# A change to a kernel

A Trainium2 kernel in raw Bass. Each change is traced through the code before it is run; then its result is given, and at the end why.

## The inputs

From the reference program:

~~~python
kernel_name = 'mk_sandwich_d1_jaxref_r8_9dc564'
~~~

The reference program's inputs, by name, type and shape:

~~~text
L0_attn_x: float32 [8, 256, 128]
L0_attn_W_qkv: float32 [128, 384]
L0_attn_b_qkv: float32 [384]
L0_attn_W_out: float32 [128, 128]
L0_attn_b_out: float32 [128]
L0_attn_rel_bias: float32 [257, 16]
L0_ffn_w1_w: float32 [512, 128]
L0_ffn_w1_s: float32 [512]
L0_ffn_w2_w: float32 [512, 128]
L0_ffn_w2_s: float32 [512]
L0_ffn_h1_w: float32 [512, 512]
L0_ffn_h1_s: float32 [512]
L0_ffn_h2_w: float32 [512, 512]
L0_ffn_h2_s: float32 [512]
L0_ffn_w3_w: float32 [128, 512]
L0_ffn_w3_s: float32 [128]
~~~

## The kernel

This version passes the check below. Parts that the changes do not touch are left out, as marked.

~~~python
import concourse.bass as bass
from concourse import mybir
# ... lines 3 to 8 stand in the diff
H, DK = 16, 8
HID = 512
P = 128
EPS = 1e-5
TOK = B * S
NT = TOK // P
TPB = S // P
MAX_REL = 128
REL = 2 * MAX_REL + 1
WIN = P + S
EXT = WIN + P - 1
CH = 512
NCH = TOK // CH
TPC = CH // P
NK = HID // P
PAIRS = H // 2
GROUPS = H // 4
HALF = H // 2
PARTS = 4
KROWS = PARTS * DK
# ... lines 29 to 34 stand in the diff
    n = ap.shape[-1]
    return bass.AP(tensor=ap.tensor, offset=ap.offset + n - 1, ap=[list(ap.ap[0]), [-1, n]])
def reverse_rows(ap):
    (row, m), (_, n) = ap.ap[1], ap.ap[2]
    return bass.AP(tensor=ap.tensor, offset=ap.offset + n - 1, ap=[list(ap.ap[0]), [row, m], [-1, n]])
def build(nc, x, wq, wk, wv, bq, bk, bv, wo, bo, ext, ext_max, w1, s1, w2, s2, h1, h1s, h2, h2s, w3, w3s,
          ident_in, out):
    ctx = ExitStack()
    with ctx:
        def sb(name, shape, dt=F32):
            return ctx.enter_context(nc.sbuf_tensor(name, shape, dt))
        def sem(name):
            return ctx.enter_context(nc.semaphore(name))
        ident = sb("ident", [P, P])
        identr = sb("identr", [P, P], F32R)
        wq_sb = sb("wq_sb", [P, D])
        wk_sb = sb("wk_sb", [P, D])
        wv_sb = sb("wv_sb", [P, D])
        wo_sb = sb("wo_sb", [P, D])
# ... lines 54 to 60 stand in the diff
        rstd = sb("rstd", [P, TPC])
# ... lines 62 to 77 stand in the diff
        ring = sb("ring", [P, PRING * 4 * S])
        probs = ring[:, :].rearrange("p (a k j n) -> p a k j n", a=PRING, k=2, j=2)
        bias_raw = ring[:, 0:2 * 4 * WIN].rearrange("p (a h c) -> p a h c", a=2, h=4)
        oT = big[:, H * WIN:H * WIN + 2 * GROUPS * S].rearrange(
            "p (a g n) -> p a g n", a=2, g=GROUPS)
        qk_f = big[:, H * WIN:H * WIN + 2 * CH].rearrange("p (a n) -> p a n", a=2)
# ... lines 84 to 102 stand in the diff
        misc = ctx.enter_context(nc.psum_tensor("misc", [P, 512], F32))
        bank = [st[0][:, 0, :], st[0][:, 1, :], st[1][:, 0, :], st[1][:, 1, :],
                ms[0][:, :, :].rearrange("p a n -> p (a n)"), ms[1][:, :, :].rearrange("p a n -> p (a n)"),
                pv[:, :], misc[:, :]]
        HBANK = ((0, 1, 2, 3), (4, 5, 6, 3))
        q_dram = nc.dram_tensor("q_parts", (2, P, TOK), F32, kind="Internal").ap()
        k_dram = nc.dram_tensor("k_parts", (2, P, TOK), F32, kind="Internal").ap()
        x_in = sem("x_in")
# ... lines 111 to 117 stand in the diff
        bias_hi_set = sem("bias_hi_set")
        bias_lo_set = sem("bias_lo_set")
        dve_order = sem("dve_order")
        var_set = sem("var_set")
# ... lines 122 to 136 left out
        ms_read = sem("ms_read")
        mT_ready = sem("mT_ready")
        mrow_set = sem("mrow_set")
        st_ready = sem("st_ready")
        exp_done = sem("exp_done")
        pv_ready = sem("pv_ready")
        oT_set = sem("oT_set")
# ... lines 144 to 147 left out
        y_ready = sem("y_ready")
        y_read = sem("y_read")
        y_norm = sem("y_norm")
        x1_set = sem("x1_set")
# ... lines 152 to 179 stand in the diff
            for c in range(NCH):
                sp.dma_start(xs[:, c * TPC:(c + 1) * TPC, :], xv[:, c * TPC:(c + 1) * TPC, :]).then_inc(x_in, 16)
# ... lines 182 to 189 stand in the diff
            for g in range(4):
                if g >= 2:
                    sp.wait_ge(bias_hi_set, g - 1)
                    sp.wait_ge(bias_lo_set, g - 1)
                sp.dma_start(bias_raw[:, g % 2, :, :],
                             bass.AP(tensor=ext.tensor, offset=4 * g * EXT,
                                     ap=[[1, P], [EXT, 4], [1, WIN]])).then_inc(raw_in[g % 2], 16)
                if g == 1:
                    with sp.Fori(0, NCH) as c:
                        tok = bass.ds(c * CH, CH)
                        sp.wait_ge(qk_hi_set, c * 2 + 2)
                        sp.dma_start(q_dram[0, :, tok], qk_hi[:, 0, :].bitcast(F32)).then_inc(parts_out, 16)
                        sp.dma_start(k_dram[0, :, tok], qk_hi[:, 1, :].bitcast(F32)).then_inc(parts_out, 16)
                        sp.wait_ge(qk_lo_set, c * 2 + 2)
                        sp.dma_start(q_dram[1, :, tok], qk_lo[:, 0, :].bitcast(F32)).then_inc(parts_out, 16)
                        sp.dma_start(k_dram[1, :, tok], qk_lo[:, 1, :].bitcast(F32)).then_inc(parts_out, 16)
                    sp.wait_ge(parts_out, NCH * PARTS_OUT)
                    sp.wait_ge(const_set, 4)
            def load_rows(b, par, half):
                for c in range(PARTS):
                    r = 2 * 32 * half + DK * c
                    for rows, dram, part in ((q_rows, q_dram, c // 2), (k_rows, k_dram, c % 2)):
                        src = dram[part, 64 * half:64 * (half + 1), bass.ds(b * S, S)]
                        sp.dma_start(rows[r:r + DK, par, :, :].bitcast(F32),
                                     src.rearrange("(t d) n -> d t n", d=DK)).then_inc(rows_in[half][par], 16)
            def load_mrow(b, par, half):
                sp.wait_ge(mrow_set, b * 2 + 1 + half)
                r = 64 * half + KROWS
                sp.dma_start(q_rows[r:r + 1, par, :, :].bitcast(F32), mrow[:, half, :].bitcast(F32)).then_inc(mrow_in[half], 16)
# ... lines 219 to 222 left out
            def batch(b, par, more=True, ahead=True):
                load_mrow(b, par, 1)
                if ahead:
                    sp.wait_ge(st_ready, b * PAIRS + PAIRS // 2)
                    load_rows(b + 2, par, 0)
                if more:
                    load_mrow(b + 1, 1 - par, 0)
                if ahead:
                    sp.wait_ge(st_ready, b * PAIRS + PAIRS)
                    load_rows(b + 2, par, 1)
            with sp.Fori(0, (B - 2) // 2) as i:
                batch(i * 2, 0)
                batch(i * 2 + 1, 1)
# ... lines 236 to 245 stand in the diff
            sp.wait_ge(out_done, NCH * 16)
        @block.gpsimd
        def _(pool):
            nc.gpsimd.memset(mhalf[:, :], -0.5).then_inc(const_set, 1)
            pool.wait_ge(const_set, 1)
            nc.gpsimd.memset(vx[:, :, :, DK:VC], 1.0).then_inc(const_set, 1)
            for n, r in ((2, KROWS), (3, 64 + KROWS)):
                pool.wait_ge(const_set, n)
                nc.gpsimd.memset(k_rows[r:r + 1, :, :, :].bitcast(F32), 1.0).then_inc(const_set, 1)
            def inv_std(n, width):
                pool.wait_ge(var_set, n)
                nc.gpsimd.tensor_tensor(rstd[:, 0:width], mv[:, 0:width, 1], mhalf[:, 0:width],
                                        ALU.pow).then_inc(rstd_set, 1)
            pool.wait_ge(const_set, 4)
            with pool.Fori(0, NCH) as c:
                inv_std(c + 1, TPC)
            for g in range(4):
                pool.wait_ge(bias_hi_set, g + 1)
                nc.gpsimd.tensor_tensor(bias_lo[:, 4 * g:4 * g + 4, :], reverse_rows(bias_raw[:, g % 2, :, :]),
                                        bias_hi[:, 4 * g:4 * g + 4, :].bitcast(F32),
                                        ALU.subtract).then_inc(bias_lo_set, 1)
            pool.wait_ge(v_set, NCH)
            def keep_near(b, par):
                nc.gpsimd.tensor_copy(v_near[:, par, :, :, :],
                                      vx[:, bass.ds(b * TPB, TPB), :, :]).then_inc(v_near_set, 1)
            keep_near(0, 0)
            keep_near(1, 1)
            def batch(b, par):
                pool.wait_ge(pv_ready, b * GROUPS + GROUPS)
                keep_near(b + 2, par)
                inv_std(b * 2 + NCH + 1, TPB)
                inv_std(b * 2 + NCH + 2, TPB)
            with pool.Fori(0, (B - 2) // 2) as i:
                batch(i * 2, 0)
                batch(i * 2 + 1, 1)
# ... lines 281 to 286 stand in the diff
        def _(dve):
            nc.vector.memset(pv[:, :], 0.0).then_inc(psum_zeroed, 1)
            dve.wait_ge(qkv_w_in, 160)
            nc.vector.tensor_copy(identr[:, :], ident[:, :]).then_inc(identr_set, 1)
            held = [0]
            def hold(semaphore, value):
                dve.wait_ge(semaphore, value)
                if not isinstance(value, int):
                    held[0] += 1
                    nc.vector.memset(pad[0:1, held[0] % PADS:held[0] % PADS + 1], 0.0)
            def moments(src, tiles, base):
                for t in range(tiles):
                    last = nc.vector.bn_stats(stats[:, t, :], src(t))
                last.then_inc(dve_order, 1)
                hold(dve_order, base + 1)
                for t in range(tiles):
                    last = nc.vector.bn_aggr(mv[:, t, :], stats[:, t, :])
                last.then_inc(dve_order, 1)
                dve.wait_ge(dve_order, base + 2)
                nc.vector.tensor_scalar(mv[:, 0:tiles, 1], mv[:, 0:tiles, 1], EPS, None, ALU.add).then_inc(var_set, 1)
            def normalize(dst, src, t):
                return nc.vector.tensor_scalar(dst, src, mv[:, t, 0:1], rstd[:, t:t + 1], ALU.subtract, ALU.mult)
            scale = float(1.0 / DK ** 0.5)
            dve.wait_ge(x_in, NCH * 16)
            dve.wait_ge(const_set, 4)
            def chunk(c, first=False):
# ... lines 313 to 317 left out
                for t in range(TPC):
                    last = normalize(xn[:, t, :], tile(t), t)
# ... lines 320 to 342 left out
            def maxima(b, s):
                for it in range(TPB):
                    hold(ms_ready, b * (2 * PAIRS) + (2 * s + it + 1))
                    for k in range(2):
                        h = 2 * s + k
                        col = P - it * P
                        last = nc.vector.tensor_tensor_reduce(
# ... lines 350 to 353 left out
            def weigh(b, it):
                dve.wait_ge(o_ready, b * TPB + it + 1)
# ... lines 356 to 359 left out
                nc.vector.tensor_tensor(
                    on[:, it, :].rearrange("p (h d) -> p h d", h=H), heads[:, :, 0:DK],
                    rsum[:, :].rearrange("p (h o) -> p h o", o=1).broadcast_to((P, H, DK)),
                    ALU.mult).then_inc(on_set, 1)
            def attn_moments(b):
                dve.wait_ge(y_ready, b + 1)
                nc.vector.tensor_tensor(y[:, :, :], misc[:, 0:TPB * D].rearrange("p (t d) -> p t d", t=TPB),
                                        bo_bc[:, :].rearrange("p (o d) -> p o d", o=1).broadcast_to((P, TPB, D)),
                                        ALU.add).then_inc(y_read, 1)
                hold(y_read, b + 1)
                moments(lambda t: y[:, t, :], TPB, b * 6 + base + 2)
            def residual(b, tile):
                dve.wait_ge(rstd_set, b * 2 + NCH + 1)
                for t in range(TPB):
                    last = normalize(y[:, t, :], y[:, t, :], t)
                last.then_inc(y_norm, 1)
                dve.wait_ge(y_norm, b + 1)
                xb = xs[:, bass.ds(b * TPB, TPB), :] if not isinstance(b, int) else xs[:, TPB * b:TPB * b + TPB, :]
                nc.vector.tensor_tensor(xb, xb, y[:, :, :], ALU.add).then_inc(x1_set, 1)
                hold(x1_set, b + 1)
                moments(lambda t: xs[:, bass.ds(b * TPB + t, 1), :].rearrange("p o d -> p (o d)"), TPB,
                        b * 6 + base + 4)
            def second_norm(b):
                dve.wait_ge(rstd_set, b * 2 + NCH + 2)
                if not (isinstance(b, int) and b == 0):
                    dve.wait_ge(zT_ready, b)
# ... lines 386 to 395 stand in the diff
                        if s == 5:
# ... lines 397 to 432 stand in the diff
                    last = normalize(xn[:, t, :], xn[:, t, :], t)
                last.then_inc(y3_norm, 1)
# ... lines 435 to 443 stand in the diff
                act.wait_ge(xnT_ready, c + 1)
                if not first:
                    act.wait_ge(v_ready, c)
                nc.scalar.copy(xT[:, :], bank[0]).then_inc(xT_set, 1)
                if not first:
                    act.wait_ge(parts_out, c * PARTS_OUT)
                for i in range(2):
                    act.wait_ge(qk_f_set, c * 2 + (i + 1))
                    nc.scalar.copy(qk_hi[:, i, :], qk_f[:, i, :]).then_inc(qk_hi_set, 1)
            chunk(0, first=True)
            with act.Fori(1, NCH) as c:
                chunk(c)
            for g in range(4):
                act.wait_ge(raw_in[g % 2], 16 * (g // 2 + 1))
                nc.scalar.copy(bias_hi[:, 4 * g:4 * g + 4, :], reverse_rows(bias_raw[:, g % 2, :, :])).then_inc(bias_hi_set, 1)
            def minus_max(b, half):
# ... lines 460 to 462 left out
                nc.scalar.mul(mrow[:, half, :], misc[0:HALF, 0:S], -1.0).then_inc(mrow_set, 1)
            def probabilities(b, s, first=False):
                act.wait_ge(st_ready, b * PAIRS + (s + 1))
                if not (first and s < PRING):
                    act.wait_ge(pv_ready, b * GROUPS + ((s - PRING) // 2 + 1))
                nc.scalar.activation(probs[:, s % PRING, :, :, :].rearrange("p k j n -> p (k j n)"),
                                     st[s % 2][:, :, :].rearrange("p k n -> p (k n)"), ACT.Exp).then_inc(exp_done, 1)
            def keep_weighted(b, par, g):
                act.wait_ge(pv_ready, b * GROUPS + (g + 1))
                nc.scalar.copy(oT[:, par, g, :], pv[:, 0:S]).then_inc(oT_set, 1)
            def keep_onT(b):
                act.wait_ge(onT_ready, b + 1)
# ... lines 475 to 481 stand in the diff
                    if s == 1:
                        minus_max(b, 1)
                    if s == 4 and not first:
# ... lines 485 to 497 stand in the diff
                batch(i * 2 + 2, 0)
            batch(B - 1, 1, more=False)
# ... lines 500 to 522 stand in the diff
            pe.wait_ge(qkv_w_in, 160)
            def chunk(c, first=False):
                pe.wait_ge(xn_set, c + 1)
                if not first:
                    pe.wait_ge(xT_set, c)
                for t in range(TPC):
                    last = nc.tensor.transpose(bank[0][:, t * P:(t + 1) * P], xn[:, t, :], ident[:, :])
                last.then_inc(xnT_ready, 1)
# ... lines 531 to 533 left out
                mm(bank[1], wq_sb[:, :], xT[:, :], start=True, stop=True).then_inc(q_ready, 1)
                mm(bank[2], wk_sb[:, :], xT[:, :], start=True, stop=True).then_inc(k_ready, 1)
                if not first:
                    pe.wait_ge(v_set, c)
                for t in range(TPC):
                    last = mm(bank[3][:, t * P:(t + 1) * P], xT[:, t * P:(t + 1) * P], wv_sb[:, :],
                              start=True, stop=True)
                last.then_inc(v_ready, 1)
# ... lines 542 to 547 left out
            def max_scores(b, par, s, first=False):
                if s % (PAIRS // 2) == 0:
                    pe.wait_ge(rows_in[s // (PAIRS // 2)][par], b * (ROW_DMAS * 8) + ROW_DMAS * (16 - 8 * par))
                for it in range(TPB):
                    if not (first and s == 0):
                        pe.wait_ge(ms_read, b * (2 * PAIRS) + (2 * s + it - 1))
                    for k in range(2):
                        h = 2 * s + k
                        last = mm(ms[it][:, k, :], rows(q_rows, par, h, 0)[:, it * P:(it + 1) * P],
                                  rows(k_rows, par, h, 0), start=True, stop=True)
                    last.then_inc(ms_ready, 1)
            def maxima_T(b, half):
                pe.wait_ge(ms_read, b * (2 * PAIRS) + PAIRS * (half + 1))
                for it in range(TPB):
                    last = mm(misc[0:HALF, it * P:(it + 1) * P], mx[:, it, half * HALF:(half + 1) * HALF],
                              ident[:, :], start=True, stop=True)
                last.then_inc(mT_ready, 1)
            def scores(b, par, s, first=False):
# ... lines 566 to 569 left out
                for k in range(2):
# ... lines 571 to 574 left out
                    for j, jt in enumerate((1, 0)):
                        last = mm(o[:, j * S:(j + 1) * S], rows(k_rows, par, h, 1)[:, jt * P:(jt + 1) * P],
                                  rows(q_rows, par, h, 1), start=False, stop=(j == 1))
                last.then_inc(st_ready, 1)
            def weighted(b, par, g, first=False):
# ... lines 580 to 584 left out
                for j, jt in enumerate((1, 0)):
                    for r in range(4):
                        h = 4 * g + r
                        last = mm(pv[32 * r:32 * r + VC, 0:S], v_near[:, par, jt, h, :],
                                  probs[:, (2 * g + r // 2) % PRING, r % 2, j, :], start=(j == 0), stop=(j == 1))
                last.then_inc(pv_ready, 1)
            def back(b, par, it):
# ... lines 592 to 595 left out
                for g in range(GROUPS):
                    last = nc.tensor.transpose(misc[:, g * P:(g + 1) * P], oT[:, par, g, it * P:(it + 1) * P],
                                               ident[:, :])
                last.then_inc(o_ready, 1)
            def heads_T(b):
                pe.wait_ge(on_set, b * TPB + TPB)
                for it in range(TPB):
                    last = nc.tensor.transpose(misc[:, it * P:(it + 1) * P], on[:, it, :], ident[:, :])
                last.then_inc(onT_ready, 1)
            def project(b):
                pe.wait_ge(onT_set, b + 1)
                for it in range(TPB):
                    last = mm(misc[:, it * P:(it + 1) * P], onT[:, it * P:(it + 1) * P], wo_sb[:, :],
                              start=True, stop=True)
                last.then_inc(y_ready, 1)
            def norm_T(b):
                pe.wait_ge(z_set, b + 1)
                for it in range(TPB):
                    last = nc.tensor.transpose(misc[:, it * P:(it + 1) * P], z[:, it, :], ident[:, :])
                last.then_inc(zT_ready, 1)
            pe.wait_ge(qk_f_set, 2 * NCH)
            pe.wait_ge(v_set, NCH)
            for s in range(PAIRS):
# ... lines 619 to 622 left out
            pe.wait_ge(bias_lo_set, 4)
            pe.wait_ge(psum_zeroed, 1)
            def batch(b, par, first=False, more=True):
                for s in range(PAIRS):
# ... lines 627 to 637 stand in the diff
                    if s >= 2 and s % 2 == 0:
                        weighted(b, par, s // 2 - 1, first)
                    if s == 1 and not first:
                        pe.wait_ge(mrow_set, b * 2 + 2)
                        back(b - 1, 1 - par, 0)
                    if s == 2 and not first:
                        back(b - 1, 1 - par, 1)
                    if s == 3 and not first:
                        heads_T(b - 1)
                    if s == 4 and not first:
                        project(b - 1)
                    if s == 5 and more:
                        if first:
                            pe.wait_ge(mrow_set, 2)
# ... lines 652 to 693 stand in the diff
                            pe.wait_ge(a1_set, c * NK + (k - NK + 1))
# ... lines 695 to 731 stand in the diff
    import concourse.bacc as bacc
    from concourse.bass_utils import run_bass_kernel_spmd
    a = {k.removeprefix("L0_"): np.asarray(v) for k, v in inputs.items()}
    w = a["attn_W_qkv"]
    bqkv = a["attn_b_qkv"]
    rel = np.ascontiguousarray(a["attn_rel_bias"].T)
# ... lines 738 to 744 stand in the diff
        "bq": col(bqkv[0:D]), "bk": col(bqkv[D:2 * D]), "bv": bqkv[None, 2 * D:3 * D],
# ... lines 746 to 754 stand in the diff
    nc = bacc.Bacc("TRN2", target_bir_lowering=False, num_devices=1)
    args = [nc.dram_tensor(k, v.shape, mybir.dt.from_np(v.dtype), kind="ExternalInput").ap() for k, v in arrays.items()]
    out = nc.dram_tensor("out", (TOK, D), F32, kind="ExternalOutput").ap()
    build(nc, *args, out)
    r = run_bass_kernel_spmd(nc, [arrays], core_ids=[0])
    return r.results[0]["out"].reshape(B, S, D)
~~~

## The check

Each version is built for the chip and then run in the instruction-level simulator with its race detector on. The run must end, and the outputs must be finite and agree with the reference within bounds. A version can fail by a data race, a semaphore race, a deadlock, NaN or inf, wrong values, a read of memory that it has not written, or a refusal by the build. The simulator fills memory that was never written with NaN and refuses most reads of bytes that still belong to an earlier tile.

## Change 1, to the kernel above

~~~diff
--- before.py
+++ after.py
@@ -3,6 +3,8 @@
 from contextlib import ExitStack
 F32 = mybir.dt.float32
 F32R = mybir.dt.float32r
+I32 = mybir.dt.int32
+AX = mybir.AxisListType
 ALU = mybir.AluOpType
 ACT = mybir.ActivationFunctionType
 B, S, D = 8, 256, 128
@@ -29,6 +31,9 @@
 VC = DK + 1
 PADS = 128
 PRING = 4
+W1, W2, W_H1, W_H2, W3 = 0, HID, 2 * HID, 2 * HID + NK * HID, 2 * HID + 2 * NK * HID
+WCOLS = W3 + NK * D
+WPIECE = 512
 def windows(ap, start, step, count, width):
     return bass.AP(tensor=ap.tensor, offset=ap.offset + start, ap=[list(ap.ap[0]), [step, count], [1, width]])
 def reverse(ap):
@@ -54,7 +59,6 @@
         bq_sb = sb("bq_sb", [P, 2])
         bv_bc = sb("bv_bc", [P, D])
         bo_bc = sb("bo_bc", [P, D])
-        w3s_bc = sb("w3s_bc", [P, D])
         xs = sb("xs", [P, NT, D])
         stats = sb("stats", [P, TPC, 6])
         mv = sb("mv", [P, TPC, 2])
@@ -62,16 +66,23 @@
         mhalf = sb("mhalf", [P, TPC])
         xn = sb("xn", [P, TPC, D])
         xT = sb("xT", [P, CH])
-        qk_hi = sb("qk_hi", [P, 2, CH], F32R)
-        qk_lo = sb("qk_lo", [P, 2, CH], F32R)
-        q_rows = sb("q_rows", [P, 2, HALF, S], F32R)
-        k_rows = sb("k_rows", [P, 2, HALF, S], F32R)
+        z_parts = sb("z_parts", [P, 2, TOK], F32R)
+        qk_hi = z_parts[:, 0, 0:2 * CH].rearrange("p (i n) -> p i n", i=2)
+        qk_lo = z_parts[:, 1, 0:2 * CH].rearrange("p (i n) -> p i n", i=2)
+        room = sb("room", [P, 2 * H * WIN + 4 * HALF * S], F32R)
+        bias_hi = room[:, 0:H * WIN].rearrange("p (h c) -> p h c", h=H)
+        bias_lo = room[:, H * WIN:2 * H * WIN].rearrange("p (h c) -> p h c", h=H)
+        rows_at = 2 * H * WIN
+        q_rows = room[:, rows_at:rows_at + 2 * HALF * S].rearrange(
+            "p (a h n) -> p a h n", a=2, h=HALF)
+        k_rows = room[:, rows_at + 2 * HALF * S:rows_at + 4 * HALF * S].rearrange(
+            "p (a h n) -> p a h n", a=2, h=HALF)
+        g_parts = room[:, 0:2 * NK * TOK].rearrange("p (a k n) -> p a k n", a=2, k=NK)
+        a1_parts = room[:, 2 * NK * TOK:2 * NK * (TOK + CH)].rearrange("p (a k n) -> p a k n", a=2, k=NK)
         vx = sb("vx", [P, NT, H, VC])
         v_near = sb("v_near", [P, 2, TPB, H, VC])
         big = sb("big", [P, NK * TOK])
         bias_max = big[:, 0:H * WIN].rearrange("p (h c) -> p h c", h=H)
-        bias_hi = sb("bias_hi", [P, H, WIN], F32R)
-        bias_lo = sb("bias_lo", [P, H, WIN], F32R)
         pad = sb("pad", [P, PADS])
         mx = sb("mx", [P, TPB, H])
         mrow = sb("mrow", [HALF, 2, S], F32R)
@@ -84,19 +95,19 @@
         rsum = sb("rsum", [P, H])
         on = sb("on", [P, TPB, D])
         onT = sb("onT", [P, S])
-        y = sb("y", [P, TPB, D])
-        z = sb("z", [P, TPB, D])
-        zT = sb("zT", [P, TOK])
-        w1_sb = sb("w1_sb", [P, HID])
-        w2_sb = sb("w2_sb", [P, HID])
-        h1_sb = sb("h1_sb", [P, NK, HID])
-        h2_sb = sb("h2_sb", [P, NK, HID])
-        w3_sb = sb("w3_sb", [P, NK, D])
+        y_and_z = sb("y_and_z", [P, 2 * TPB * D])
+        y = y_and_z[:, 0:TPB * D].rearrange("p (t d) -> p t d", t=TPB)
+        z = y_and_z[:, TPB * D:2 * TPB * D].rearrange("p (t d) -> p t d", t=TPB)
+        w_hi = sb("w_hi", [P, WCOLS], F32R)
+        w_lo = big[:, 0:WCOLS]
+        w_low_max = sb("w_low_max", [P, WCOLS // WPIECE])
+        w_low_top = sb("w_low_top", [P, 1])
+        w_low_any = sb("w_low_any", [1, 1])
         hs = sb("hs", [P, 4, NK])
-        g0 = big[:, :].rearrange("p (k n) -> p k n", k=NK)
-        a1 = ring[:, 0:NK * CH].rearrange("p (k n) -> p k n", k=NK)
-        a2 = ring[:, NK * CH:2 * NK * CH].rearrange("p (k n) -> p k n", k=NK)
+        w3s_sb = sb("w3s_sb", [P, 1])
+        act_f = ring[:, 0:2 * NK * CH].rearrange("p (a k n) -> p a k n", a=2, k=NK)
         gate = sb("gate", [P, 2, CH])
+        y3T = y_and_z[:, 0:CH]
         st = [ctx.enter_context(nc.psum_tensor(f"st{i}", [P, 2, 2 * S], F32)) for i in range(2)]
         ms = [ctx.enter_context(nc.psum_tensor(f"ms{i}", [P, 2, S], F32)) for i in range(2)]
         pv = ctx.enter_context(nc.psum_tensor("pv", [P, 512], F32))
@@ -111,7 +122,8 @@
         qkv_w_in = sem("qkv_w_in")
         max_bias_in = sem("max_bias_in")
         raw_in = [sem(f"raw_in{i}") for i in range(2)]
-        ffn_w_in = sem("ffn_w_in")
+        scales_in = sem("scales_in")
+        ffn_w_in = [sem(f"ffn_w_in{i}") for i in range(5)]
         const_set = sem("const_set")
         psum_zeroed = sem("psum_zeroed")
         identr_set = sem("identr_set")
@@ -152,28 +164,47 @@
         v_near_set = sem("v_near_set")
         z_set = sem("z_set")
         zT_ready = sem("zT_ready")
-        zT_set = sem("zT_set")
+        z_hi_set = sem("z_hi_set")
+        z_lo_set = sem("z_lo_set")
+        w_hi_set = sem("w_hi_set")
+        w_lo_set = sem("w_lo_set")
+        w_low_max_set = sem("w_low_max_set")
+        w_low_top_set = sem("w_low_top_set")
+        w_low_row = sem("w_low_row")
+        w_low_any_set = sem("w_low_any_set")
         up_ready = sem("up_ready")
         silu_done = sem("silu_done")
-        g0_set = sem("g0_set")
+        gate_set = sem("gate_set")
+        g_hi_set = sem("g_hi_set")
+        g_lo_pool = sem("g_lo_pool")
+        g_lo_dve = sem("g_lo_dve")
         a1_ready = sem("a1_ready")
         a1_set = sem("a1_set")
+        a1_hi_set = sem("a1_hi_set")
+        a1_lo_set = sem("a1_lo_set")
         a2_ready = sem("a2_ready")
         a2_set = sem("a2_set")
+        a2_hi_set = sem("a2_hi_set")
+        a2_lo_set = sem("a2_lo_set")
         y3_ready = sem("y3_ready")
-        y3_read = sem("y3_read")
+        y3T_set = sem("y3T_set")
+        y3_back = sem("y3_back")
+        y3_set = sem("y3_set")
         y3_norm = sem("y3_norm")
         out_set = sem("out_set")
         out_done = sem("out_done")
         block = ctx.enter_context(nc.Block())
+        def layer_parts(c, i, k):
+            if i == 0:
+                return a1_parts[:, 0, k, :], a1_parts[:, 1, k, :]
+            tok = bass.ds(c * CH, CH)
+            return g_parts[:, 0, k, tok], g_parts[:, 1, k, tok]
         ROW_DMAS = 2 * PARTS
         PARTS_OUT = 4 * 16
-        def loop_batches(eng, batch):
-            batch(0, 0)
-            with eng.Fori(0, (B - 2) // 2) as i:
-                batch(i * 2 + 1, 1)
-                batch(i * 2 + 2, 0)
-            batch(B - 1, 1)
+        def matrix_of(piece):
+            return sum(piece * WPIECE >= at for at in (W2, W_H1, W_H2, W3))
+        WPIECES = WCOLS // WPIECE
+        PIECES_AT = ((), (0, 1), (), (2,), (3, 4), (5,), (6, 7), (8, 9, 10))
         @block.sync
         def _(sp):
             xv = x.rearrange("(t p) d -> p t d", p=P)
@@ -182,8 +213,7 @@
                 if c == 0:
                     for dst, src in ((ident, ident_in), (wq_sb, wq), (wk_sb, wk), (wv_sb, wv), (bq_sb[:, 0:1], bq),
                                      (bq_sb[:, 1:2], bk), (bv_bc, bv.broadcast_to((P, D))),
-                                     (wo_sb, wo), (bo_bc, bo.broadcast_to((P, D))),
-                                     (w3s_bc, w3s.broadcast_to((P, D)))):
+                                     (wo_sb, wo), (bo_bc, bo.broadcast_to((P, D))), (w3s_sb, w3s)):
                         sp.dma_start(dst[:, :], src).then_inc(qkv_w_in, 16)
             sp.dma_start(bias_max[:, :, :], bass.AP(tensor=ext_max.tensor, offset=0,
                                                     ap=[[1, P], [EXT, H], [1, WIN]])).then_inc(max_bias_in, 16)
@@ -236,10 +266,11 @@
             batch(B - 2, 0, ahead=False)
             batch(B - 1, 1, more=False, ahead=False)
             ov = out.rearrange("(t p) d -> p t d", p=P)
-            for dst, src in ((w1_sb[:, :], w1), (w2_sb[:, :], w2), (h1_sb[:, :, :], h1), (h2_sb[:, :, :], h2),
-                             (w3_sb[:, :, :], w3), (hs[:, 0, :], s1), (hs[:, 1, :], s2), (hs[:, 2, :], h1s),
-                             (hs[:, 3, :], h2s)):
-                sp.dma_start(dst, src).then_inc(ffn_w_in, 16)
+            for i, (dst, src) in enumerate(((hs[:, 0, :], s1), (hs[:, 1, :], s2), (hs[:, 2, :], h1s), (hs[:, 3, :], h2s))):
+                sp.dma_start(dst, src).then_inc(scales_in, 16)
+            sp.wait_ge(ms_read, B * 2 * PAIRS)
+            for i, (at, src) in enumerate(((W1, w1), (W2, w2), (W_H1, h1), (W_H2, h2), (W3, w3))):
+                sp.dma_start(w_lo[:, at:at + src.shape[-1]], src).then_inc(ffn_w_in[i], 16)
             with sp.Fori(0, NCH) as c:
                 sp.wait_ge(out_set, c + 1)
                 sp.dma_start(ov[:, bass.ds(c * TPC, TPC), :], xs[:, bass.ds(c * TPC, TPC), :]).then_inc(out_done, 16)
@@ -281,6 +312,12 @@
             for b in (B - 2, B - 1):
                 inv_std(b * 2 + NCH + 1, TPB)
                 inv_std(b * 2 + NCH + 2, TPB)
+            with pool.Fori(0, NCH) as c:
+                for k in range(0, NK, 2):
+                    pool.wait_ge(g_hi_set, c * NK + (k + 1))
+                    tok = bass.ds(c * CH, CH)
+                    nc.gpsimd.tensor_tensor(g_parts[:, 1, k, tok], act_f[:, 0, k, :],
+                                            g_parts[:, 0, k, tok].bitcast(F32), ALU.subtract).then_inc(g_lo_pool, 1)
             with pool.Fori(0, NCH) as c:
                 inv_std(c + NCH + 2 * B + 1, TPC)
         @block.vector
@@ -386,10 +423,26 @@
                 for t in range(TPB):
                     last = normalize(z[:, t, :], xs[:, bass.ds(b * TPB + t, 1), :].rearrange("p o d -> p (o d)"), t)
                 last.then_inc(z_set, 1)
+            def z_low(b):
+                dve.wait_ge(z_hi_set, b + 1)
+                tok = bass.ds(b * S, S)
+                nc.vector.tensor_tensor(z_parts[:, 1, tok], misc[:, 0:S], z_parts[:, 0, tok].bitcast(F32),
+                                        ALU.subtract).then_inc(z_lo_set, 1)
+            def weights_low(piece):
+                cols = slice(piece * WPIECE, (piece + 1) * WPIECE)
+                dve.wait_ge(w_hi_set, piece + 1)
+                nc.vector.tensor_tensor(w_lo[:, cols], w_lo[:, cols], w_hi[:, cols].bitcast(F32),
+                                        ALU.subtract).then_inc(w_lo_set, 1)
+                dve.wait_ge(w_lo_set, piece + 1)
+                nc.vector.tensor_reduce(w_low_max[:, piece:piece + 1], w_lo[:, cols], AX.X, ALU.max,
+                                        apply_absolute_value=True).then_inc(w_low_max_set, 1)
             for s in range(PAIRS):
                 maxima(0, s)
             def batch(b, par, post=True, more=True):
                 for s in range(PAIRS):
+                    if not more:
+                        for piece in PIECES_AT[s]:
+                            weights_low(piece)
                     if post:
                         if s in (2, 3):
                             weigh(b - 1, s - 2)
@@ -397,36 +450,59 @@
                             attn_moments(b - 1)
                         if s == 6:
                             residual(b - 1, None)
-                        if s == 7:
-                            second_norm(b - 1)
                     if more:
                         maxima(b + 1, s)
+                    if post and s == 6:
+                        second_norm(b - 1)
+                    if post and s == 7:
+                        z_low(b - 1)
             batch(0, 0, post=False)
             with dve.Fori(0, (B - 2) // 2) as i:
                 batch(i * 2 + 1, 1)
                 batch(i * 2 + 2, 0)
             batch(B - 1, 1, more=False)
+            dve.wait_ge(w_low_max_set, WPIECES)
+            nc.vector.tensor_reduce(w_low_top[:, :], w_low_max[:, :], AX.X, ALU.max).then_inc(w_low_top_set, 1)
             weigh(B - 1, 0)
             weigh(B - 1, 1)
             attn_moments(B - 1)
             residual(B - 1, None)
             second_norm(B - 1)
-            dve.wait_ge(ffn_w_in, 144)
-            with dve.Fori(0, NCH) as c:
+            z_low(B - 1)
+            dve.wait_ge(w_low_row, 1)
+            nc.vector.tensor_reduce(w_low_any[:, :], misc[0:1, S:S + P], AX.X, ALU.max).then_inc(w_low_any_set, 1)
+            dve.wait_ge(scales_in, 64)
+            def gates(c, first=False):
+                def low(k):
+                    dve.wait_ge(g_hi_set, c * NK + (k + 1))
+                    tok = bass.ds(c * CH, CH)
+                    nc.vector.tensor_tensor(g_parts[:, 1, k, tok], act_f[:, 0, k, :],
+                                            g_parts[:, 0, k, tok].bitcast(F32), ALU.subtract).then_inc(g_lo_dve, 1)
                 for k in range(NK):
                     dve.wait_ge(silu_done, c * NK + (k + 1))
+                    if not first:
+                        if k % 2 == 0:
+                            dve.wait_ge(g_lo_pool, c * (NK // 2) + (k // 2 - NK // 2 + 1))
+                        else:
+                            hold(g_lo_dve, c * (NK // 2) + (k // 2 - NK // 2 + 1))
                     nc.vector.scalar_tensor_tensor(
-                        out=g0[:, k, bass.ds(c * CH, CH)], in0=bank[2 * k + 1], scalar=hs[:, 1, k:k + 1],
-                        in1=gate[:, k % 2, :], op0=ALU.mult, op1=ALU.mult).then_inc(g0_set, 1)
+                        out=act_f[:, 0, k, :], in0=bank[2 * k + 1], scalar=hs[:, 1, k:k + 1],
+                        in1=gate[:, k % 2, :], op0=ALU.mult, op1=ALU.mult).then_inc(gate_set, 1)
+                    if k == 2:
+                        low(1)
+                low(3)
+            gates(0, first=True)
+            with dve.Fori(1, NCH) as c:
+                gates(c)
             base3 = base + 6 * B
-            def last_norm(c, first=False):
-                if not first:
-                    dve.wait_ge(out_set, c)
-                dve.wait_ge(y3_ready, c + 1)
-                nc.vector.tensor_tensor(xn[:, :, :], bank[7].rearrange("p (t d) -> p t d", t=TPC),
-                                        w3s_bc[:, :].rearrange("p (o d) -> p o d", o=1).broadcast_to((P, TPC, D)),
-                                        ALU.mult).then_inc(y3_read, 1)
-                hold(y3_read, c + 1)
+            def layer_low(c, i):
+                for k in range(NK):
+                    dve.wait_ge((a1_hi_set, a2_hi_set)[i], c * NK + (k + 1))
+                    hi, lo = layer_parts(c, i, k)
+                    nc.vector.tensor_tensor(lo, act_f[:, i, k, :], hi.bitcast(F32),
+                                            ALU.subtract).then_inc((a1_lo_set, a2_lo_set)[i], 1)
+            def last_norm(c):
+                dve.wait_ge(y3_set, c + 1)
                 moments(lambda t: xn[:, t, :], TPC, c * 2 + base3)
                 dve.wait_ge(rstd_set, c + (NCH + 2 * B + 1))
                 for t in range(TPC):
@@ -435,9 +511,13 @@
                 dve.wait_ge(y3_norm, c + 1)
                 xc = xs[:, bass.ds(c * TPC, TPC), :]
                 nc.vector.tensor_tensor(xc, xc, xn[:, :, :], ALU.add).then_inc(out_set, 1)
-            last_norm(0, first=True)
+            layer_low(0, 0)
+            layer_low(0, 1)
             with dve.Fori(1, NCH) as c:
-                last_norm(c)
+                layer_low(c, 0)
+                layer_low(c, 1)
+                last_norm(c - 1)
+            last_norm(NCH - 1)
         @block.scalar
         def _(act):
             def chunk(c, first=False):
@@ -475,7 +555,11 @@
                 nc.scalar.copy(onT[:, :], misc[:, 0:S]).then_inc(onT_set, 1)
             def keep_zT(b):
                 act.wait_ge(zT_ready, b + 1)
-                nc.scalar.copy(zT[:, bass.ds(b * S, S)], misc[:, 0:S]).then_inc(zT_set, 1)
+                nc.scalar.copy(z_parts[:, 0, bass.ds(b * S, S)], misc[:, 0:S]).then_inc(z_hi_set, 1)
+            def weights_high(piece):
+                act.wait_ge(ffn_w_in[matrix_of(piece)], 16)
+                cols = slice(piece * WPIECE, (piece + 1) * WPIECE)
+                nc.scalar.copy(w_hi[:, cols], w_lo[:, cols]).then_inc(w_hi_set, 1)
             minus_max(0, 0)
             def batch(b, par, first=False, more=True):
                 for s in range(PAIRS):
@@ -485,13 +569,16 @@
                         keep_onT(b - 1)
                     if s == 6 and more:
                         minus_max(b + 1, 0)
+                    if not more:
+                        for piece in PIECES_AT[s]:
+                            weights_high(piece)
+                    if s == 7 and not first:
+                        keep_zT(b - 1)
                     probabilities(b, s, first)
                     if s == 0 and not first:
                         keep_weighted(b - 1, 1 - par, GROUPS - 1)
                     if s >= 2 and s % 2 == 0:
                         keep_weighted(b, par, s // 2 - 1)
-                if not first:
-                    keep_zT(b - 1)
             batch(0, 0, first=True)
             with act.Fori(0, (B - 2) // 2) as i:
                 batch(i * 2 + 1, 1)
@@ -500,23 +587,57 @@
             keep_weighted(B - 1, 1, GROUPS - 1)
             keep_onT(B - 1)
             keep_zT(B - 1)
-            act.wait_ge(ffn_w_in, 144)
+            act.wait_ge(scales_in, 64)
             def gates(c, first=False):
+                def high(k):
+                    act.wait_ge(gate_set, c * NK + (k + 1))
+                    nc.scalar.copy(g_parts[:, 0, k, bass.ds(c * CH, CH)], act_f[:, 0, k, :]).then_inc(g_hi_set, 1)
                 for k in range(NK):
                     act.wait_ge(up_ready, c * NK + (k + 1))
                     if not (first and k < 2):
-                        act.wait_ge(g0_set, c * NK + (k - 1))
+                        act.wait_ge(gate_set, c * NK + (k - 1))
                     nc.scalar.activation(gate[:, k % 2, :], bank[2 * k], ACT.Silu,
                                          scale=hs[:, 0, k:k + 1]).then_inc(silu_done, 1)
+                    if k > 0:
+                        high(k - 1)
+                high(NK - 1)
             gates(0, first=True)
             with act.Fori(1, NCH) as c:
                 gates(c)
-            with act.Fori(0, NCH) as c:
-                for i, (ready, dst, done) in enumerate(((a1_ready, a1, a1_set), (a2_ready, a2, a2_set))):
-                    for k in range(NK):
-                        act.wait_ge(ready, c * NK + (k + 1))
-                        nc.scalar.activation(dst[:, k, :], bank[HBANK[i][k]], ACT.Gelu,
-                                             scale=hs[:, 2 + i, k:k + 1]).then_inc(done, 1)
+            def layer(c, i, first=False):
+                ready, done, hi_set, lo_set = ((a1_ready, a1_set, a1_hi_set, a1_lo_set),
+                                               (a2_ready, a2_set, a2_hi_set, a2_lo_set))[i]
+                for k in range(NK):
+                    act.wait_ge(ready, c * NK + (k + 1))
+                    if not first:
+                        act.wait_ge(lo_set, c * NK + (k - NK + 1))
+                    nc.scalar.activation(act_f[:, i, k, :], bank[HBANK[i][k]], ACT.Gelu,
+                                         scale=hs[:, 2 + i, k:k + 1]).then_inc(done, 1)
+                    act.wait_ge(done, c * NK + (k + 1))
+                    nc.scalar.copy(layer_parts(c, i, k)[0], act_f[:, i, k, :]).then_inc(hi_set, 1)
+            def keep_y3T(c):
+                act.wait_ge(y3_ready, c + 1)
+                nc.scalar.mul(y3T[:, :], bank[7], w3s_sb[:, 0:1]).then_inc(y3T_set, 1)
+            def keep_y3(c, first=False):
+                act.wait_ge(y3_back, c + 1)
+                if not first:
+                    act.wait_ge(out_set, c)
+                nc.scalar.copy(xn[:, :, :].rearrange("p t d -> p (t d)"), bank[7]).then_inc(y3_set, 1)
+            act.wait_ge(g_lo_pool, NCH * NK // 2)
+            act.wait_ge(g_lo_dve, NCH * NK // 2)
+            layer(0, 0, first=True)
+            layer(0, 1, first=True)
+            layer(1, 0)
+            keep_y3T(0)
+            layer(1, 1)
+            keep_y3(0, first=True)
+            with act.Fori(2, NCH) as c:
+                layer(c, 0)
+                keep_y3T(c - 1)
+                layer(c, 1)
+                keep_y3(c - 1)
+            keep_y3T(NCH - 1)
+            keep_y3(NCH - 1)
         @block.tensor
         def _(pe):
             mm = nc.tensor.matmul
@@ -627,11 +748,19 @@
                     if more:
                         max_scores(b + 1, 1 - par, s)
                     if s == 1:
+                        if not more:
+                            pe.wait_ge(z_lo_set, b - 1)
                         if first:
                             pe.wait_ge(mrow_set, 1)
                         else:
                             pe.wait_ge(oT_set, b * GROUPS)
                         maxima_T(b, 1)
+                    if s == 7 and not first:
+                        if more:
+                            pe.wait_ge(mrow_set, b * 2 + 3)
+                        else:
+                            pe.wait_ge(y_read, b)
+                        norm_T(b - 1)
                     scores(b, par, s, first)
                     if s == 0 and not first:
                         weighted(b - 1, 1 - par, GROUPS - 1)
@@ -652,42 +781,40 @@
                         else:
                             pe.wait_ge(y_read, b)
                         maxima_T(b + 1, 0)
-                    if s == 7 and not first:
-                        if more:
-                            pe.wait_ge(mrow_set, b * 2 + 3)
-                        else:
-                            pe.wait_ge(y_read, b)
-                        norm_T(b - 1)
             batch(0, 0, first=True)
             with pe.Fori(0, (B - 2) // 2) as i:
                 batch(i * 2 + 1, 1)
                 batch(i * 2 + 2, 0)
             batch(B - 1, 1, more=False)
             weighted(B - 1, 1, GROUPS - 1)
-            pe.wait_ge(zT_set, B - 1)
+            pe.wait_ge(z_lo_set, B - 1)
             back(B - 1, 1, 0)
             back(B - 1, 1, 1)
             heads_T(B - 1)
             project(B - 1)
             pe.wait_ge(y_read, B)
             norm_T(B - 1)
-            pe.wait_ge(ffn_w_in, 144)
-            pe.wait_ge(exp_done, B * PAIRS)
-            pe.wait_ge(ms_read, B * 2 * PAIRS)
-            pe.wait_ge(oT_set, B * GROUPS)
-            pe.wait_ge(zT_set, B)
-            def gates(c, first=False):
+            pe.wait_ge(w_low_top_set, 1)
+            mm(misc[0:1, S:S + P], w_low_top[:, :], ident[:, :], start=True, stop=True).then_inc(w_low_row, 1)
+            def product(o, weight, x, j, exact):
+                hi, lo = x
+                w = w_hi[:, weight]
+                mm(o, w, hi, start=(j == 0), stop=False)
+                last = mm(o, w, lo, start=False, stop=exact)
+                if not exact:
+                    mm(o, w_lo[:, weight], hi.bitcast(F32), start=False, stop=False)
+                    last = mm(o, w_lo[:, weight], lo.bitcast(F32), start=False, stop=True)
+                return last
+            def columns(at, j, k, width):
+                return slice(at + j * width + k * P, at + j * width + (k + 1) * P)
+            def gates(c, exact, first=False):
+                zc = [z_parts[:, a, bass.ds(c * CH, CH)] for a in range(2)]
                 for k in range(NK):
                     if not first:
-                        pe.wait_ge(g0_set, c * NK + (k - NK + 1))
-                    zc = zT[:, bass.ds(c * CH, CH)]
-                    mm(bank[2 * k], w1_sb[:, k * P:(k + 1) * P], zc, start=True, stop=True)
-                    mm(bank[2 * k + 1], w2_sb[:, k * P:(k + 1) * P], zc, start=True, stop=True).then_inc(up_ready, 1)
-            gates(0, first=True)
-            with pe.Fori(1, NCH) as c:
-                gates(c)
-            pe.wait_ge(g0_set, NCH * NK)
-            def layer1(c, first=False):
+                        pe.wait_ge(gate_set, c * NK + (k - NK + 1))
+                    product(bank[2 * k], columns(W1, 0, k, HID), zc, 0, exact)
+                    product(bank[2 * k + 1], columns(W2, 0, k, HID), zc, 0, exact).then_inc(up_ready, 1)
+            def layer1(c, exact, first=False):
                 for k in range(NK):
                     if not first:
                         if k < 3:
@@ -695,37 +822,62 @@
                         else:
                             pe.wait_ge(a2_set, c * NK)
                     for j in range(NK):
-                        last = mm(bank[HBANK[0][k]], h1_sb[:, j, k * P:(k + 1) * P], g0[:, j, bass.ds(c * CH, CH)],
-                                  start=(j == 0), stop=(j == NK - 1))
+                        last = product(bank[HBANK[0][k]], columns(W_H1, j, k, HID), layer_parts(c, 1, j), j, exact)
                     last.then_inc(a1_ready, 1)
-            def layer2(c, first=False):
-                pe.wait_ge(a1_set, c * NK + NK)
+            def layer2(c, exact, first=False):
                 for k in range(NK):
                     if not first and k < 3:
                         pe.wait_ge(a2_set, c * NK + (k - NK + 1))
                     for j in range(NK):
-                        last = mm(bank[HBANK[1][k]], h2_sb[:, j, k * P:(k + 1) * P], a1[:, j, :],
-                                  start=(j == 0), stop=(j == NK - 1))
+                        if k == 0:
+                            pe.wait_ge(a1_lo_set, c * NK + (j + 1))
+                        last = product(bank[HBANK[1][k]], columns(W_H2, j, k, HID), layer_parts(c, 0, j), j, exact)
                     last.then_inc(a2_ready, 1)
-            def layer3(c, first=False):
-                pe.wait_ge(a2_set, c * NK + NK)
+            def layer3(c, exact, first=False):
                 if not first:
-                    pe.wait_ge(y3_read, c)
+                    pe.wait_ge(y3_set, c)
+                for j in range(NK):
+                    pe.wait_ge(a2_lo_set, c * NK + (j + 1))
+                    last = product(bank[7], columns(W3, j, 0, D), layer_parts(c, 1, j), j, exact)
+                last.then_inc(y3_ready, 1)
+            def tokens_back(c):
+                pe.wait_ge(y3T_set, c + 1)
                 for t in range(TPC):
-                    for j in range(NK):
-                        last = mm(bank[7][:, t * P:(t + 1) * P], a2[:, j, t * P:(t + 1) * P], w3_sb[:, j, :],
-                                  start=(j == 0), stop=(j == NK - 1))
-                last.then_inc(y3_ready, 1)
-            layer1(0, first=True)
-            layer2(0, first=True)
-            layer1(1)
-            layer3(0, first=True)
-            layer2(1)
-            with pe.Fori(2, NCH) as c:
-                layer1(c)
-                layer3(c - 1)
-                layer2(c)
-            layer3(NCH - 1)
+                    last = nc.tensor.transpose(bank[7][:, t * P:(t + 1) * P], y3T[:, t * P:(t + 1) * P], ident[:, :])
+                last.then_inc(y3_back, 1)
+            def ffn(exact):
+                gates(0, exact, first=True)
+                with pe.Fori(1, NCH) as c:
+                    gates(c, exact)
+                pe.wait_ge(gate_set, NCH * NK)
+                pe.wait_ge(g_hi_set, NCH * NK)
+                pe.wait_ge(g_lo_pool, NCH * NK // 2)
+                pe.wait_ge(g_lo_dve, NCH * NK // 2)
+                layer1(0, exact, first=True)
+                layer2(0, exact, first=True)
+                layer1(1, exact)
+                layer3(0, exact, first=True)
+                layer2(1, exact)
+                tokens_back(0)
+                with pe.Fori(2, NCH) as c:
+                    layer1(c, exact)
+                    layer3(c - 1, exact)
+                    layer2(c, exact)
+                    tokens_back(c - 1)
+                layer3(NCH - 1, exact)
+                tokens_back(NCH - 1)
+            pe.wait_ge(w_hi_set, WPIECES)
+            pe.wait_ge(exp_done, B * PAIRS)
+            pe.wait_ge(ms_read, B * 2 * PAIRS)
+            pe.wait_ge(oT_set, B * GROUPS)
+            pe.wait_ge(z_hi_set, B)
+            pe.wait_ge(z_lo_set, B)
+            pe.wait_ge(w_low_any_set, 1)
+            some_low = pe.value_load(w_low_any[0:1, 0:1].bitcast(I32))
+            with pe.If(some_low != 0):
+                ffn(exact=False)
+            with pe.Else():
+                ffn(exact=True)
     return nc
 def kernel(**inputs):
     import numpy as np
@@ -738,7 +890,7 @@
     pad = ((0, 0), (P - 1, EXT - REL - (P - 1)))
     col = lambda v: v.reshape(-1, 1)
     tiles = lambda v: v.reshape(NK, P).T
-    weights = lambda m, n: m.T.reshape(NK, P, n).transpose(1, 0, 2)
+    weights = lambda m: m.T.reshape(NK, P, -1).transpose(1, 0, 2).reshape(P, -1)
     arrays = {
         "x": a["attn_x"].reshape(TOK, D),
         "wq": w[:, 0:D], "wk": w[:, D:2 * D], "wv": w[:, 2 * D:3 * D],
@@ -746,9 +898,9 @@
         "wo": a["attn_W_out"], "bo": a["attn_b_out"][None, :],
         "ext": np.pad(rel, pad, mode="edge")[:, ::-1], "ext_max": np.pad(rel[:, ::-1], pad, mode="edge")[:, ::-1],
         "w1": a["ffn_w1_w"].T, "s1": tiles(a["ffn_w1_s"]), "w2": a["ffn_w2_w"].T, "s2": tiles(a["ffn_w2_s"]),
-        "h1": weights(a["ffn_h1_w"], HID), "h1s": tiles(a["ffn_h1_s"]),
-        "h2": weights(a["ffn_h2_w"], HID), "h2s": tiles(a["ffn_h2_s"]),
-        "w3": weights(a["ffn_w3_w"], D), "w3s": a["ffn_w3_s"][None, :],
+        "h1": weights(a["ffn_h1_w"]), "h1s": tiles(a["ffn_h1_s"]),
+        "h2": weights(a["ffn_h2_w"]), "h2s": tiles(a["ffn_h2_s"]),
+        "w3": weights(a["ffn_w3_w"]), "w3s": col(a["ffn_w3_s"]),
         "ident_in": np.eye(P, dtype=np.float32),
     }
     arrays = {k: np.ascontiguousarray(v) for k, v in arrays.items()}
~~~

### Trace

1. The diff, in order:
   - constants W1..W3, WCOLS, WPIECE.
   - SBUF: `z_parts` (with `qk_hi`/`qk_lo` inside it), `room` (bias parts, rows, later `g_parts`/`a1_parts`), `w_hi`, `w_lo` over `big`, `act_f` over `ring`, `y_and_z`, `y3T`.
   - new semaphores.
   - SP: scales, and weights into `w_lo`.
   - Pool: even-k low parts.
   - DVE: `z_low`, `weights_low`, a maximum of the low parts, `gates`, `layer_low`, `last_norm`.
   - ACT: `keep_zT` moved, `weights_high`, `gates`, `layer`, `keep_y3T`, `keep_y3`.
   - PE: `norm_T` moved, a row of maxima into `misc`, products in parts, an If.
   - Host layouts of the weights.

2. Space. The declarations are all visible. In bytes per partition:
   - identities 1024, wq..wo 2048, bq and the two broadcasts 1032, xs 8192.
   - stats, mv, rstd, mhalf 160; xn and xT 4096; z_parts 16384; room 81920.
   - vx 9216, v_near 2304, big 32768, pad 512, mx 128, mrow 2048, ring 16384.
   - rsum, on, onT 2112; y_and_z 2048; w_hi 22528; small new ones 56; hs 64; gate 4096.
   - The total is 209120 against about 208 KiB by the Trainium skill's SBUF page, so about 3,700 bytes are spare before any padding of small tensors. It fits.

3. Extents. WCOLS = 3072-512+2560+512 = 5632 = 11*512, and `PIECES_AT` names pieces 0 to 10. `w_lo` is `big[0:5632]`, inside `bias_max` (0:6144) and below `oT` (6144:8192). `room` holds 12288+8192 = 20480 floats; `g_parts` takes 16384 and `a1_parts` 4096, which ends at 20480 exactly. `act_f` is 4096 floats, all of `ring`.

4. Can the weight DMA land on `bias_max` still in use? SP has `sp.wait_ge(ms_read, B * 2 * PAIRS)` = 128, and `maxima` raises it twice per s: 16 per batch, 128 after `maxima(7, 7)`. The last reader is done. ACT then waits `ffn_w_in[matrix_of(piece)]`, and DVE overwrites `w_lo[:, cols]` only after `w_hi_set`. Closed.

5. Does the piece schedule deadlock in the last batch? SP must first pass `load_mrow(7, 1)`, waiting `mrow_set` 16. ACT at s=1 issues `minus_max(b, 1)` before `weights_high(0)`, so SP proceeds. DVE at s=3 waits piece 2, which ACT does at s=3 before needing `onT`. At s=6 DVE needs pieces 6 and 7 from ACT's s=6, and ACT needs `zT_ready` only at s=7. No cycle.

6. Moved `norm_T(b-1)`, at s=7 ahead of `scores`. It writes `misc` after `mrow_set >= 2b+3`, met by `minus_max(b+1, 0)` at ACT's s=6. DVE's `second_norm(b-1)` stands after `maxima(b+1, 6)`, whose scores PE issued earlier. ACT's `keep_zT` precedes `probabilities(b, 7)`. No cycle.

7. Next overwrite of `misc` in a middle trip: could `maxima_T(b, 1)` at s=1 overtake `z_low(b-2)` on DVE? With `more`, `max_scores(b+1, ..., 1)` at it=0 waits `ms_read >= (b+1)*16+1`, raised by `maxima(b+1, 0)`, which DVE runs after that `z_low`. For the last batch the added `pe.wait_ge(z_lo_set, b - 1)` = 6 covers `z_low(5)`. Closed.

8. Gates. c=1, k=0: DVE waits `g_lo_pool` 2+(0-2+1) = 1, so the Pool read of `act_f[:,0,0]` is done, and Pool itself waited for `g_hi_set`. k=1 holds `g_lo_dve` 1. ACT's silu waits `gate_set` 3 at c=1, k=0, after the last reader of `gate[0]`. PE waits `gate_set` 1. `low(1)` at k=2 needs `high(1)`, which needs silu 2, which needs `gate_set` 1. It runs.

9. `room` under `g_parts`: ACT writes it after `gate_set`, itself after `up_ready`, and the skill's tensor-engine page states that matmuls complete in program order, so all score reads of bias and rows are over.

10. Layers. Does `a1_parts` get overwritten while `layer2(c-1)` reads it? ACT waits `a1_ready` of chunk c, and PE issues `layer1(c)` after `layer2(c-1)`. `g_parts` at chunk c takes a2 after `layer1(c)`. Bank 3: layer2's k=3 comes after all four `a1_lo_set`. Bank 7: `layer3(c)` waits `y3_set` c, `tokens_back(c)` waits `y3T_set` c+1. `keep_y3(1)` needs `out_set` 1, from `last_norm(0)` on DVE after `layer_low(1, 1)`. These close.

11. The tail of PE before the FFN:
    `norm_T(B - 1)`
    `pe.wait_ge(w_low_top_set, 1)`
    `mm(misc[0:1, S:S + P], w_low_top[:, :], ident[:, :], ...)`.
    `misc` is [P, 512] fp32, 2 KiB, exactly one bank. The write goes to columns 256 to 383 of partition 0. What else is in `misc` then? `norm_T(7)` raised `zT_ready` to 8, which releases ACT: `nc.scalar.copy(z_parts[:, 0, ...], misc[:, 0:S])`. After `z_hi_set` 8, DVE's `z_low(7)` reads `misc[:, 0:S]` too. Bytes are disjoint, but bank and quadrant 0 are the same.

12. Does a wait order them? `w_low_top_set` becomes 1 on DVE before `weigh(B - 1, 0)`, and thus before `project(7)` and `norm_T(7)`; by the time PE reaches it, it is already met. The waits `z_hi_set` B and `z_lo_set` B stand after the matmul, just before the If; the earlier `z_lo_set` wait is B-1 = 7 and concerns `z_low(6)`. So the matmul follows the transposes directly while ACT begins the copy those transposes released. The skill's PSUM page says two engines on one bank and quadrant collide even at disjoint columns, raising an error, and must be guarded by bank.

13. The read back: DVE's `w_low_any` waits `w_low_row`, and PE waits `w_low_any_set` before `value_load`. That part is ordered. Both branches raise the same counts.

14. Weighing: space, counts and aliases close. The unclosed access is the `w_low_row` matmul into `misc` against ACT's `keep_zT(B-1)` and DVE's `z_low(B-1)`. It is unordered on every schedule, and the overlap with ACT's copy is near certain. The doubt is whether the detector takes disjoint columns of a bank as a conflict; the check counts bank conflicts as races. Forecast: a data race on the `misc` bank.

Verdict before the run: it fails with a data race (chance of passing: 27 in 100).

### Result

The version failed with a data race.

~~~text
PsumBankConflict: PSUM bank conflict (core 0): Activation READ(misc) and the earlier PE WRITE(misc) both use PSUM bank 7, partitions 0-31, and nothing orders them: the earlier instruction is PE instruction #1209 and engine Activation is only synchronized with PE instructions through #1208.
Prior Instruction I-2991 :  PE Matmult wait:S[w_low_top_set]>=1 out=[dt.float32@misc_set+256:[[512, 1], [1, 128]]] in=[dt.float32@ident_set:[[128, 128], [1, 128]], dt.float32@w_low_top_set:[[1, 128], [1, 1]]] start_tensor_calc=True stop_tensor_calc=True tile_size=(128, 32) tile_position=(0, 0)  update:S[w_low_row]++1
Current Instruction I-1739 : ACT TensorCopy wait:S[zT_ready]>=8 out=[dt.float32r@z_parts_set+1792:[[4096, 128], [1, 256]]] in=[dt.float32@misc_set:[[512, 128], [1, 256]]]  update:S[z_hi_set]++1
~~~

## Trying a fix

Steps 11 and 12 already found it. PE instruction #1209 is the `w_low_row` matmul; Activation is synchronized only through #1208, consistent with its wait `zT_ready` >= 8. The repair must make that matmul wait for both remaining readers of `misc`, `keep_zT(B - 1)` and `z_low(B - 1)`.

~~~diff
--- before.py
+++ after.py
@@ -795,4 +795,5 @@
             pe.wait_ge(y_read, B)
             norm_T(B - 1)
+            pe.wait_ge(z_lo_set, B)
             pe.wait_ge(w_low_top_set, 1)
             mm(misc[0:1, S:S + P], w_low_top[:, :], ident[:, :], start=True, stop=True).then_inc(w_low_row, 1)
~~~

`z_lo_set` reaches B only after `z_low(B - 1)`, which itself waits for ACT's last `z_hi_set`, so one wait orders both readers before the matmul. DVE waits for `w_low_row` only after that `z_low`, so no cycle forms. No count or space changes; the later `z_lo_set` wait becomes redundant. The remaining risk is a fault in the If or the FFN tail that the first stop hid, though their waits appear to close. Chance of passing: 83 in 100.

The patched version stopped with an error in the simulator.

~~~text
RuntimeError: I-3791: start=False matmul into st0 outside an open accumulation group in that PSUM bank (none started, already stopped, or the data belongs to another group): missing start=True?
~~~

### A second try, on top of the first

The first fault is gone: no `misc` conflict is reported, and another fault that it hid shows. The message names a `start=False` matmul into `st0`, with no accumulation group open in that bank. `gates` makes one `product` per bank, so its group closes properly. `layer1(0)`, k=0, makes four into `bank[HBANK[0][0]]`, a bank of `st0`. With `exact` true, j=0 ends in the low matmul with `stop=exact`; j=1 then begins with `start=(j == 0)`, false, on a closed group. The other branch repeats it through `stop=True`. Change 1 replaced `stop=(j == NK - 1)` by these flags. The stop must fall only on the last j, and `product` is the one place that serves `layer1`, `layer2` and `layer3`; `gates` has one term.

~~~diff
--- before.py
+++ after.py
@@ -798,12 +798,12 @@
             pe.wait_ge(w_low_top_set, 1)
             mm(misc[0:1, S:S + P], w_low_top[:, :], ident[:, :], start=True, stop=True).then_inc(w_low_row, 1)
-            def product(o, weight, x, j, exact):
+            def product(o, weight, x, j, exact, n=NK):
                 hi, lo = x
                 w = w_hi[:, weight]
                 mm(o, w, hi, start=(j == 0), stop=False)
-                last = mm(o, w, lo, start=False, stop=exact)
+                last = mm(o, w, lo, start=False, stop=exact and j == n - 1)
                 if not exact:
                     mm(o, w_lo[:, weight], hi.bitcast(F32), start=False, stop=False)
-                    last = mm(o, w_lo[:, weight], lo.bitcast(F32), start=False, stop=True)
+                    last = mm(o, w_lo[:, weight], lo.bitcast(F32), start=False, stop=(j == n - 1))
                 return last
             def columns(at, j, k, width):
@@ -814,6 +814,6 @@
                     if not first:
                         pe.wait_ge(gate_set, c * NK + (k - NK + 1))
-                    product(bank[2 * k], columns(W1, 0, k, HID), zc, 0, exact)
-                    product(bank[2 * k + 1], columns(W2, 0, k, HID), zc, 0, exact).then_inc(up_ready, 1)
+                    product(bank[2 * k], columns(W1, 0, k, HID), zc, 0, exact, 1)
+                    product(bank[2 * k + 1], columns(W2, 0, k, HID), zc, 0, exact, 1).then_inc(up_ready, 1)
             def layer1(c, exact, first=False):
                 for k in range(NK):
~~~

Each layer bank now opens at j=0 and closes on the last matmul of j=3, in both branches; `gates` passes n=1 and still closes at once. No semaphore count, order or space changes, and each group finishes before its bank is reused. The run has not yet gone past the first layer, so a race or wrong value in the later layers or the return of tokens could still show. Their waits and weight columns recount correctly. Chance of passing: 82 in 100.

The patched version passed the check.

The run confirms that both messages are gone; it was not run on a chip. The wait cures the conflict and gives up any overlap of the row matmul with `keep_zT(B - 1)` and `z_low(B - 1)`; the later `pe.wait_ge(z_lo_set, B)` is now redundant. The first try's "must make that matmul wait" is too strong: a bank already read out would also do. The second try changes only `stop` flags and quiets the check's group rule; the wait of the first try is what removes the race. A run takes one branch of the If, so the other's flags are not proven.

## Why change 1 failed

The deciding rule, in the message and the Trainium skill's PSUM page: two engines on one bank and quadrant must be ordered, even at disjoint columns. Before the change PE issued nothing into `misc` between `norm_T(B - 1)` and its wait for `zT_set` B, so the last copy out of the bank was over before the next write. DVE's `z_low(B - 1)` reads the same bank, equally unordered with the row matmul; the message does not name it, so that pair is likely, not run.

The second fault has its own rule, enforced by the simulator for plain `mm` calls like those here: a matmul with `start=False` must fall inside a group that no earlier `stop` has closed.

On a chip. That page reports a hardware error and wrong reads on trn2, so a run on a chip would be harmed whenever the accesses overlap; that overlap is not run. By the same page `last_mm` has no observable effect on hardware, so the early `stop` is a fault of the check's rule.

The trace in hindsight. Steps 11 and 12 decided it, and they hold. The result settles the doubt in step 14: the detector does count disjoint columns of one bank and quadrant as a conflict. The near certain overlap in step 14 is a guess about timing; the message shows only missing order. Step 4's count of 128 rests on left-out `ms_read` increments in `maxima`. The trace missed the second fault: step 10 weighed the waits of the layers but not the flags, and `product` set `stop` on its last matmul at every j.

To carry over. When a change adds a matmul into spare columns of a PSUM bank, list every other engine's reads and writes of that bank and quadrant, and check that each is ordered before or after the matmul; a semaphore that was met before those accesses does not order them. When it moves an accumulation into a helper, check that `start` falls only on the first matmul of the whole group and, for this check, `stop` only on the last.
